# A change to a kernel

A Trainium2 kernel in raw Bass. Each change is traced through the code before it is run; then its result is given, and at the end why.

## The inputs

The reference program's inputs, by name, type and shape:

~~~text
x: float32 [8, 64, 256, 256]
L0_conv_mlp1_w: float32 [192, 64]
L0_conv_mlp1_b: float32 [192]
L0_conv_mlp2_w: float32 [64, 64]
L0_conv_mlp2_b: float32 [64]
L0_conv_sa1_w: float32 [64, 64]
L0_conv_sa2_w: float32 [128, 64]
L0_conv_bn_gamma: float32 [64]
L0_conv_bn_beta: float32 [64]
L1_conv_w1_real: float32 [64, 64, 32, 32]
L1_conv_w1_imag: float32 [64, 64, 32, 32]
L1_conv_w2_real: float32 [64, 64, 32, 32]
L1_conv_w2_imag: float32 [64, 64, 32, 32]
~~~

## The kernel

This version passes the check below. Parts that the changes do not touch are left out, as marked.

~~~python
from contextlib import ExitStack
import concourse.bass as bass
from concourse import mybir
import numpy as np
F32 = mybir.dt.float32
ACT = mybir.ActivationFunctionType
ALU = mybir.AluOpType
AX_X = mybir.AxisListType.X
P = 128
B, C, H, W = 8, 64, 256, 256
M1, M2 = 32, 32
NPIX = H * W
# ... lines 13 to 20 left out
MR = 2 * SP_
# ... lines 22 to 78 left out
def program(nc, x, w1m, b1m, w2m, b2m, sa1, sa2, gamma, beta, wr1, wi1, wr2, wi2, const, out):
    top = ExitStack()
    with top:
# ... lines 82 to 111 left out
        with ph:
# ... lines 113 to 148 left out
            with nc.Block() as block:
# ... lines 150 to 178 left out
                def _(act):
                    act.sem_inc(stat_act, 2)
                    act.sem_inc(edge_order, 1)
                    with act.Fori(0, B) as b:
                        k = 0
                        for t in range(NT):
# ... lines 185 to 198 left out
                            act.sem_inc(stat_act, 1)
                @block.vector
                def _(dve):
                    dve.sem_inc(stat_dve, 2)
# ... lines 203 to 361 left out
                    v.tensor_tensor(col[:, 13:14], k1, col[:, 1:2], ALU.mult).then_inc(prep, 1)
                    dve.wait_ge(prep, at_("Bneg"))
                    v.tensor_tensor(col[:, 14:15], col[:, 10:11], col[:, 13:14], ALU.subtract).then_inc(prep, 1)
                    dve.wait_ge(prep, at_("Bias"))
                    v.tensor_copy(params[:, 0:B, 1], col[:, 14:15].to_broadcast([P, B]))
                    v.tensor_copy(params[:, 0:B, 2], bank(4, B)).then_inc(prep, 1)
                    dve.wait_ge(prep, at_("npsum"))
                    v.tensor_scalar(sm[:, 31, :], sm[:, 21, :], float(NPIX), None, ALU.mult)
                    v.tensor_tensor(diag[:, :, :], ident[0:C, 0:C].unsqueeze(1).to_broadcast([C, B, C]),
                                    sm[0:C, 6, :].unsqueeze(2).to_broadcast([C, B, C]), ALU.mult).then_inc(prep, 1)
                    dve.wait_ge(prep, at_("td"))
                    for d, (edge, sg) in enumerate(((23, 2.0), (23, -2.0), (22, 2.0), (22, -2.0))):
                        last = v.scalar_tensor_tensor(out=td[:, d, :], in0=sm[:, edge, :], scalar=sg,
                                                      in1=sm[:, 31, :], op0=ALU.mult, op1=ALU.add)
                    last.then_inc(prep, 1)
                    dve.wait_ge(prep, at_("pool_copy"))
                    v.tensor_copy(asb[:, :], psum[0:B, 0:C]).then_inc(prep, 1)
                    dve.wait_ge(prep, at_("at"))
                    v.tensor_copy(at[:, :], bank(1, B, C)).then_inc(prep, 1)
                    dve.wait_ge(prep, at_("h0"))
                    v.tensor_copy(soft[:, 0, :], bank(3, C, B)).then_inc(prep, 1)
                    dve.wait_ge(prep, at_("hmax"))
                    v.tensor_tensor(soft[:, 5, :], bank(3, P, B)[:, C:P], soft[:, 0, :], ALU.max).then_inc(prep, 1)
                    dve.wait_ge(prep, at_("l0"))
                    v.tensor_tensor(soft[:, 1, :], soft[:, 0, :], soft[:, 5, :], ALU.subtract)
                    v.tensor_tensor(soft[:, 2, :], bank(3, P, B)[:, C:P], soft[:, 5, :], ALU.subtract).then_inc(prep, 1)
                    dve.wait_ge(prep, at_("esum"))
                    v.tensor_tensor(soft[:, 0, :], soft[:, 3, :], soft[:, 4, :], ALU.add).then_inc(prep, 1)
                    dve.wait_ge(prep, at_("rsum"))
                    v.reciprocal(soft[:, 5, :], soft[:, 0, :]).then_inc(prep, 1)
                    dve.wait_ge(prep, at_("bar"))
                    v.tensor_tensor(soft[:, 1, :], soft[:, 3, :], soft[:, 5, :], ALU.mult)
                    v.tensor_tensor(soft[:, 2, :], soft[:, 4, :], soft[:, 5, :], ALU.mult).then_inc(prep, 1)
                    dve.wait_ge(prep, at_("bart"))
                    v.tensor_copy(bart[:, :], bank(0, B)).then_inc(prep, 1)
                    dve.wait_ge(prep, at_("z"))
                    v.tensor_scalar(sm[:, 13, :], bank(1, B), b1c[:, :], None, ALU.add).then_inc(prep, 1)
                    dve.wait_ge(prep, at_("zb"))
                    v.tensor_tensor(sm[:, 14, :], sm[:, 13, :], bart[:, :], ALU.mult).then_inc(prep, 1)
                    dve.wait_ge(prep, at_("mask"))
                    v.tensor_tensor(mb[:, :, :], bart[:, :].unsqueeze(2).to_broadcast([P, B, NS]),
                                    dmask.unsqueeze(1).to_broadcast([P, B, NS]), ALU.mult).then_inc(prep, 1)
                    dve.wait_ge(prep, at_("w2s"))
                    v.tensor_tensor(w2s[:, :, :], bank(2).rearrange('p (b c) -> p b c', b=B),
                                    w2t[:, 0, :].unsqueeze(1).to_broadcast([P, B, C]), ALU.mult).then_inc(prep, 1)
                    dve.wait_ge(prep, at_("cb"))
                    v.tensor_scalar(sm[:, 15, :], bank(3, B), vec[:, 0:1], None, ALU.add).then_inc(prep, 1)
                    dve.wait_ge(prep, at_("cbr"))
                    v.tensor_tensor(params[:, 0:B, 3], sm[:, 15, :], r, ALU.mult).then_inc(prep, 1)
                    dve.wait_ge(prep, at_("rhs"))
                    for b in range(B):
                        last = v.tensor_tensor(rhs[:, b, :, :], w2s[:, b, :].unsqueeze(1).to_broadcast([P, NS, C]),
                                               mb[:, b, :].unsqueeze(2).to_broadcast([P, NS, C]), ALU.mult)
                    last.then_inc(prep, 1)
                    dve.wait_ge(prep, at_("wall"))
                    mats = psum[:, 0:B * 256].rearrange("p (b d o) -> p b d o", b=B, d=NS)
                    for b in range(B):
                        for half, slot, d in LAYOUT:
                            h = slice(half * C, (half + 1) * C)
                            v.tensor_scalar(wall[h, b, slot * C:(slot + 1) * C], mats[h, b, d, :],
                                            sm[h, 6, b:b + 1], None, ALU.mult)
        ph = ExitStack()
        with ph:
            NX = 4
            XT = [sb(ph, f"mix_x{i}", [P, MR + 1, PITCH]) for i in range(NX)]
            XC = [sb(ph, f"centred{i}", [P, SC]) for i in range(2)]
            G = [sb(ph, f"gated{i}", [P, SC]) for i in range(2)]
            XO = [sb(ph, f"mix_out{i}", [P, SC]) for i in range(2)]
            SQ = sb(ph, "square", [P, SC])
            one = sb(ph, "one", [P, MR + 1])
            wcur = [sb(ph, f"wcur{i}", [P, P]) for i in range(2)]
            pcur = [sb(ph, f"pcur{i}", [P, 6]) for i in range(2)]
            loaded = [sem(f"mix_loaded{i}") for i in range(NX)]
            stored = [sem(f"mix_stored{i}") for i in range(2)]
            one_set = sem("mix_one_set")
            doubled, padded, batch_ready = sem("mix_doubled"), sem("mix_padded"), sem("mix_batch_ready")
            xc_done, sig_done, conv_done, sq_done = (sem("mix_" + n) for n in ("xc", "sig", "conv", "sq"))
            g_dve, g_pool, h_done, o_done = (sem("mix_" + n) for n in ("g_dve", "g_pool", "h", "o"))
            NB = H // MR
            NI = 2 * NB
# ... lines 442 to 448 stand in the diff
                batch = NB // NX * 32 + edge
                return i * (2 * batch) + n // NB * batch + (t // NX + 1) * 32 + (edge if q == 0 or t == NB - 1 else 0)
            def iterations(engine, body):
                with engine.Fori(0, ITER - 1) as i:
                    body(i, False)
                body(ITER - 1, True)
            with nc.Block() as block:
                @block.sync
                def _(sp):
                    with sp.Fori(0, ITER) as i:
                        for n in range(NI):
                            ch = bass.ds((i * 2 + n // NB) * C, C)
                            t, xt = n % NB, XT[n % NX]
                            sp.wait_ge(conv_done, i * NI + n + 1)
                            sp.wait_ge(xc_done, i * NI + n + 1)
                            r0 = t * MR - 1
                            lo = max(r0, 0)
                            sp.dma_start(xt[0:C, lo - r0:MR // 2 + 1, 1:W + 1],
                                         x_rows[ch, lo:r0 + MR // 2 + 1, :]).then_inc(loaded[n % NX], 16)
                            hi = min(r0 + MR + 2, H)
                            sp.dma_start(xt[C:P, MR // 2:hi - r0 - 1, 0:W],
                                         x_rows[ch, r0 + 1 + MR // 2:hi, :]).then_inc(loaded[n % NX], 16)
                            if t == 0:
                                sp.dma_start(xt[0:C, 0:1, 1:W + 1], x_rows[ch, 0:1, :]).then_inc(loaded[n % NX], 16)
                            if t == NB - 1:
                                sp.dma_start(xt[C:P, MR:MR + 1, 0:W], x_rows[ch, H - 1:H, :]
                                             ).then_inc(loaded[n % NX], 16)
                    for k in range(2):
                        sp.wait_ge(stored[k], B * NB // 2 * 32 + 16)
                @block.gpsimd
                def _(pool):
                    nc.gpsimd.memset(one[:, :], 1.0).then_inc(one_set, 1)
                    pool.wait_ge(one_set, 1)
                    pool.sem_inc(g_pool, 1)
                    def pad(i, n):
                        pool.wait_ge(doubled, i * NI + n + 1)
                        for half, to, of in ((0, 0, 1), (1, W, W - 1)):
                            h = slice(half * C, (half + 1) * C)
                            last = nc.gpsimd.tensor_tensor(XT[n % NX][h, :, to], XT[n % NX][h, :, of],
                                                           one[h, :], ALU.mult)
                        last.then_inc(padded, 1)
                    pad(0, 0)
                    pad(0, 1)
# ... lines 492 to 498 stand in the diff
                                k = n % 2
                                pool.wait_ge(padded, NI * B // 2 if final and n + 2 >= NI else i * NI + n + 3)
                                pool.wait_ge(sig_done, i * NI + n + 1)
                                nc.gpsimd.tensor_tensor(G[k][:, :], XC[k][:, :], G[k][:, :],
                                                        ALU.mult).then_inc(g_pool, 1)
                    iterations(pool, body)
                @block.tensor
                def _(pe):
                    pe.sem_inc(conv_done, NX)
                    with pe.Fori(0, ITER) as i:
                        for n in range(NI):
                            j, k = n // NB, n % 2
                            if n % NB == 0:
                                pe.wait_ge(batch_ready, i * 2 + j + 1)
                            pe.wait_ge(padded, i * NI + n + 1)
                            pe.wait_ge(h_done, i * NI + n + 1)
                            for m in range(2):
                                for q in range(4):
                                    for par in range(2):
                                        r0 = 1 - m + par + q * 4
                                        last = nc.tensor.matmul(bank(k * 4 + q, 512, C, par * C),
                                                                wcur[j][:, m * C:(m + 1) * C],
                                                                XT[n % NX][:, r0:r0 + 3:2, m:m + W],
                                                                start=(m == 0), stop=(m == 1))
                            last.then_inc(conv_done, 1)
                @block.scalar
                def _(act):
                    act.sem_inc(sq_done, 2)
                    act.sem_inc(xc_done, NX)
                    for k in range(2):
                        act.sem_inc(stored[k], 16)
                    def gate(i, n):
                        j, k = n // NB % 2, n % 2
                        if n % NB == 0:
                            act.wait_ge(batch_ready, i * 2 + n // NB + 1)
                        act.wait_ge(padded, i * NI + n + 1)
                        act.wait_ge(o_done, i * NI + n + 1)
                        for half in range(2):
                            h = slice(half * C, (half + 1) * C)
                            last = nc.scalar.activation(
                                XC[k][h, :].rearrange("p (r w) -> p r w", w=W),
                                XT[n % NX][h, 1:MR:2, 1 - half:1 - half + W],
                                ACT.Identity, bias=pcur[j][h, 4:5])
                        last.then_inc(xc_done, 1)
                        act.wait_ge(xc_done, i * NI + NX + n + 1)
                        nc.scalar.activation(G[k][:, :], XC[k][:, :], ACT.Sigmoid,
                                             bias=pcur[j][:, 1:2], scale=pcur[j][:, 0:1]).then_inc(sig_done, 1)
                    gate(0, 0)
                    gate(0, 1)
                    def body(i, final):
                        for n in range(NI):
                            j, k, y0 = n // NB, n % 2, n % NB * SP_
                            act.wait_ge(o_done, i * NI + 2 + n + 1)
                            for par in range(2):
                                act.dma_start(x1_par[bass.ds((i * 2 + j) * C, C), y0:y0 + SP_, par, :],
                                              XO[k][par * C:(par + 1) * C, :].rearrange("p (r w) -> p r w", w=W)
                                              ).then_inc(stored[k], 16)
                            if not (final and n + 2 >= NI):
                                gate(i, n + 2)
                            act.wait_ge(sq_done, i * NI + n + 2)
                            nc.scalar.activation(SQ[:, :], XO[k][:, :], ACT.Square, bias=pcur[j][:, 4:5],
                                                 accum_out=sqs[:, bass.ds(i * NI + n, 1)]).then_inc(sq_done, 1)
                    iterations(act, body)
                @block.vector
                def _(dve):
                    def take(b, j):
                        nc.vector.tensor_copy(wcur[j][:, :], wall[:, bass.ds(b, 1), :].rearrange("p a k -> p (a k)"))
                        nc.vector.tensor_copy(pcur[j][:, 0:4], params[:, bass.ds(b, 1), :].rearrange("p a k -> p (a k)"))
                        nc.vector.tensor_scalar(pcur[j][:, 4:5],
                                                params[:, bass.ds(b, 1), 2:3].rearrange("p a k -> p (a k)"),
                                                -1.0, None, ALU.mult).then_inc(batch_ready, 1)
                    def double(i, n):
                        dve.wait_ge(loaded[n % NX], bytes_of(i, n))
                        xt, h = XT[n % NX], MR // 2
                        nc.vector.tensor_copy(xt[C:P, 0:h, 0:W], xt[0:C, 1:h + 1, 1:W + 1])
                        nc.vector.tensor_copy(xt[0:C, h + 1:MR + 1, 1:W + 1], xt[C:P, h:MR, 0:W]).then_inc(doubled, 1)
                    dve.sem_inc(h_done, 2)
                    dve.sem_inc(o_done, 2)
                    take(0, 0)
                    dve.wait_ge(batch_ready, 1)
                    double(0, 0)
                    double(0, 1)
                    def body(i, final):
                        for n in range(NI):
                            j, k = n // NB, n % 2
                            if not (final and n + 2 >= NI):
                                double(i, n + 2)
                            if not on_pool(n):
                                dve.wait_ge(sig_done, i * NI + n + 1)
                                nc.vector.tensor_tensor(G[k][:, :], XC[k][:, :], G[k][:, :],
                                                        ALU.mult).then_inc(g_dve, 1)
                            dve.wait_ge(conv_done, i * NI + NX + n + 1)
                            if on_pool(n):
                                dve.wait_ge(g_pool, i * NB + 1 + n // 2 + 1)
                            else:
                                dve.wait_ge(g_dve, i * NB + n // 2 + 1)
                            nc.vector.scalar_tensor_tensor(out=G[k][:, :], in0=psum[:, k * SC:(k + 1) * SC],
                                                           scalar=pcur[j][:, 3:4], in1=G[k][:, :],
                                                           op0=ALU.add, op1=ALU.mult).then_inc(h_done, 1)
                            dve.wait_ge(h_done, i * NI + 2 + n + 1)
                            dve.wait_ge(stored[k], i * (NB * 32) + n // 2 * 32 + 16)
                            dve.wait_ge(sq_done, i * NI + n + 1)
                            nc.vector.scalar_tensor_tensor(out=XO[k][:, :], in0=XC[k][:, :],
                                                           scalar=pcur[j][:, 2:3], in1=G[k][:, :],
                                                           op0=ALU.add, op1=ALU.add,
                                                           accum_out=sums[:, bass.ds(i * NI + n, 1)]
                                                           ).then_inc(o_done, 1)
                            if n % NB == NB // 2:
                                take(i * 2 + j + 1, 1 - j)
                                dve.wait_ge(batch_ready, i * 2 + j + 2)
                    iterations(dve, body)
        ph = ExitStack()
        with ph:
            T = table(ph, ["group"])
            sv = sb(ph, "norm2_values", [P, 10, B])
            n2_tab, n2 = sem("norm2_table"), sem("norm2_steps")
            with nc.Block() as block:
                @block.sync
                def _(sp):
                    sp.dma_start(*T["group"]).then_inc(n2_tab, 16)
                @block.tensor
                def _(pe):
                    pe.wait_ge(n2_tab, 16)
                    pe.wait_ge(n2, 2)
                    nc.tensor.matmul(bank(0, 2 * B), T["group"][0], sv[:, 2:4, :].rearrange("p a b -> p (a b)"),
                                     start=True, stop=True).then_inc(n2, 1)
                @block.scalar
                def _(act):
                    act.wait_ge(n2, 6)
                    nc.scalar.activation(sv[:, 7, :], sv[:, 6, :], ACT.Sqrt).then_inc(n2, 1)
                @block.vector
                def _(dve):
                    v = nc.vector
                    inv = 1.0 / (HALF * W)
                    v.reduce_sum(sv[:, 0, :], sums[:, :].rearrange("p (b n) -> p b n", b=B), axis=AX_X)
                    v.reduce_sum(sv[:, 1, :], sqs[:, :].rearrange("p (b n) -> p b n", b=B), axis=AX_X).then_inc(n2, 1)
                    dve.wait_ge(n2, 1)
                    v.scalar_tensor_tensor(out=sv[:, 2, :], in0=sv[:, 0, :], scalar=inv, in1=params[:, 0:B, 2],
                                           op0=ALU.mult, op1=ALU.subtract)
                    v.tensor_scalar(sv[:, 3, :], sv[:, 1, :], inv, None, ALU.mult).then_inc(n2, 1)
                    dve.wait_ge(n2, 3)
                    v.tensor_copy(sv[:, 4, :], bank(0, B))
                    v.tensor_tensor(sv[:, 9, :], params[:, 0:B, 2], bank(0, B), ALU.add).then_inc(n2, 1)
                    dve.wait_ge(n2, 4)
                    v.tensor_tensor(sv[:, 5, :], sv[:, 4, :], sv[:, 4, :], ALU.mult).then_inc(n2, 1)
                    dve.wait_ge(n2, 5)
                    v.scalar_tensor_tensor(out=sv[:, 6, :], in0=bank(0, 2 * B)[:, B:], scalar=EPS, in1=sv[:, 5, :],
                                           op0=ALU.add, op1=ALU.subtract).then_inc(n2, 1)
                    dve.wait_ge(n2, 7)
                    v.reciprocal(norm2[:, 0, :], sv[:, 7, :]).then_inc(n2, 1)
                    dve.wait_ge(n2, 8)
                    v.scalar_tensor_tensor(out=norm2[:, 1, :], in0=sv[:, 9, :], scalar=-float(NPIX),
                                           in1=norm2[:, 0, :], op0=ALU.mult, op1=ALU.mult)
        ph = ExitStack()
        with ph:
            T = table(ph, ["ident", "frow", "fcol"])
            ident = T["ident"][0]
            frow = T["frow"][0].rearrange("p (a m) -> p a m", a=2)
            fcol = T["fcol"][0].rearrange("p (a k m) -> p a k m", a=2, k=2)
            XW = [sb(ph, f"fwd_x{i}", [P, 2, CG, W]) for i in range(2)]
            ED = [[sb(ph, f"fwd_{n}{i}", [P, CG, W]) for n in ("sum", "diff")] for i in range(2)]
            RS = [sb(ph, f"fwd_rows{i}", [P, 512]) for i in range(2)]
            A = [sb(ph, f"fwd_cols{i}", [P, 2, 4 * NP, C]) for i in range(2)]
            XB = sb(ph, "fwd_modes", [C, 3, KX, M2])
            ncur = [sb(ph, f"ncur{i}", [P, 2]) for i in range(2)]
            tab, loaded = sem("fwd_tables"), [sem(f"fwd_loaded{i}") for i in range(2)]
            sum_done, diff_done = sem("fwd_sum"), sem("fwd_diff")
            row_done, row_out, tr_done, tr_out = (sem("fwd_" + n) for n in ("row", "row_out", "tr", "tr_out"))
            col_done, col_act, col_dve = (sem("fwd_" + n) for n in ("col", "col_act", "col_dve"))
            cur, neg_done, modes_stored, modes_free = (sem("fwd_" + n) for n in ("cur", "neg", "stored", "free"))
            NR = C // 2
            with nc.Block() as block:
                @block.sync
                def _(sp):
                    for n in ("ident", "frow", "fcol"):
                        sp.dma_start(*T[n]).then_inc(tab, 16)
                    with sp.Fori(0, B // 2) as i:
# ... lines 676 to 685 left out
                def _(pe):
                    pe.sem_inc(row_done, 8)
                    pe.sem_inc(tr_done, 2)
                    pe.sem_inc(col_done, 10)
# ... lines 690 to 750 left out
                def _(act):
                    act.sem_inc(row_out, 2)
                    act.sem_inc(col_act, 1)
# ... lines 754 to 769 left out
                def _(dve):
                    dve.sem_inc(tr_out, 2)
                    dve.sem_inc(col_dve, 1)
                    dve.sem_inc(sum_done, 2)
# ... lines 774 to 811 left out
                def _(pool):
                    pool.sem_inc(modes_free, 1)
                    pool.sem_inc(diff_done, 2)
                    with pool.Fori(0, B // 2) as i:
# ... lines 816 to 820 left out
                        for j in range(2):
# ... lines 822 to 830 left out
                            pool.sem_inc(modes_free, 1)
                    pool.wait_ge(modes_stored, B * 48)
        ph = ExitStack()
        with ph:
# ... lines 835 to 842 left out
            with nc.Block() as block:
# ... lines 844 to 856 left out
                def _(pe):
                    pe.sem_inc(mixed, 2)
# ... lines 859 to 874 left out
                def _(act):
                    act.sem_inc(out_act, 2)
                    for j in range(2):
                        act.sem_inc(stored[j], 16)
# ... lines 879 to 894 left out
                def _(dve):
                    dve.sem_inc(out_dve, 2)
# ... lines 897 to 905 left out
        with ph:
# ... lines 907 to 921 left out
            with nc.Block() as block:
# ... lines 923 to 944 left out
                def _(pe):
                    pe.sem_inc(row_done, 2 * NR)
                    pe.sem_inc(col_done, 2)
# ... lines 948 to 970 left out
                def _(act):
                    act.sem_inc(row_out, 2)
                    act.sem_inc(y_ready, 1)
# ... lines 974 to 986 left out
                def _(dve):
                    dve.sem_inc(added, 2)
# ... lines 989 to 998 left out
                def _(pool):
                    pool.sem_inc(x_free, NX)
                    with pool.Fori(0, B // 2) as i:
                        for G0 in range(2 * NG + 1):
# ... lines 1003 to 1007 left out
                            if G0 >= 1:
                                G1 = G0 - 1
                                pool.wait_ge(stored[G1 % NX], i * (2 * NG // NX * 32) + (G1 // NX + 1) * 32)
                                pool.sem_inc(x_free, 1)
# ... lines 1012 to 1032 left out
~~~

## The check

Each version is built for the chip and then run in the instruction-level simulator with its race detector on. The run must end, and the outputs must be finite and agree with the reference within bounds. A version can fail by a data race, a semaphore race, a deadlock, NaN or inf, wrong values, a read of memory that it has not written, or a refusal by the build. The simulator fills memory that was never written with NaN and refuses most reads of bytes that still belong to an earlier tile.

## Change 1, to the kernel above

~~~diff
--- before.py
+++ after.py
@@ -442,7 +442,7 @@
             ITER = B // 2
             x1_par = x1.rearrange("b c (r e) w -> (b c) r e w", e=2)
             def on_pool(n):
-                return n % 2 == 1
+                return False
             def bytes_of(i, n):
                 q, t = n % NX, n % NB
                 edge = 16 if q in (0, NX - 1) else 0
@@ -492,7 +492,7 @@
                     def body(i, final):
                         for n in range(NI):
                             if not (final and n + 2 >= NI):
-                                if on_pool(n - 1):
+                                if False:
                                     pool.wait_ge(g_pool, i * NB + 1 + n // 2)
                                 pad(i, n + 2)
                             if on_pool(n):
~~~

### Trace

1. The diff, hunk by hunk.
   - Hunk 1: `on_pool(n)` returns False. It touches the DVE branch around `G[k]`, `XC[k]`, `g_dve` and `g_pool`, and the Pool branch that multiplies into `G[k]`.
   - Hunk 2: `pool.wait_ge(g_pool, ...)` before `pad(i, n + 2)` becomes dead code. It touches `XT`, `padded` and `g_pool`.

2. Constants. `psum[:, k * SC:(k + 1) * SC]` matches four banks per k, `bank(k * 4 + q, 512, ...)`, so SC = 2048. With W = 256 that gives SP_ = 8, MR = 16, NB = 16, NI = 32 and ITER = 4.

3. Operands of the moved multiply. On Vector, `nc.vector.tensor_tensor(G[k][:, :], XC[k][:, :], G[k][:, :], ALU.mult)` is the instruction that even n already used. G[1] and XC[1] are SBUF tiles of the same shape as G[0] and XC[0], and both inputs start at partition 0. The operands are legal, and no new memory is taken.

4. Who writes its inputs? For n = 1, `gate(0, 1)` writes XC[1], waits on `xc_done`, writes G[1] by Sigmoid and increments `sig_done` to 2. DVE waits `sig_done >= 2` before the multiply. The inputs are ordered behind ScalarE's writes.

5. Does removing the Pool wait expose `pad`? `pad` waits `doubled >= i*NI + n + 1` for its own n, then reads and writes `XT[n % NX]` columns and reads `one`. It never touches G or XC. The removed wait covered a Pool write to G that no longer exists. Matmul and gate still wait on `padded`, whose one increment per tile is unchanged, with 2 up front and NI per iteration less the final two. This closes.

6. Can anything hang? The Pool's only `g_pool` increment is now the initial 1, and both `g_pool` waits sit under False conditions: the Pool one is `if False`, the DVE one is `if on_pool(n)`. DVE increments `g_dve` once per n, so its value is never below a threshold of `i * NB + n // 2 + 1`. `sig_done` for n + 2 is posted by gate after `o_done >= i*NI + n + 3`, which DVE supplies at tile n given the initial 2. No cycle appears.

7. Does the `g_dve` wait still cover the right multiply? The threshold is `i * NB + n // 2 + 1`, a count built for one increment every second n. Now each n increments:
   - i = 0, n = 0: the multiply brings `g_dve` to 1 and the wait is for 1. Covered.
   - i = 0, n = 1: the value before the multiply is 1 and after it 2; the wait is for 1. Already met by tile 0.
   - i = 0, n = 16: before 16, after 17; the wait is for 9.
   - i = 3, n = 31: before 127, after 128; the wait is for 64.
   From n = 1 onward the wait says nothing about the current multiply.

8. Does another wait between the two instructions order them? Between the multiply and `nc.vector.scalar_tensor_tensor(out=G[k][:, :], in0=psum..., in1=G[k][:, :], ...)` stands only `dve.wait_ge(conv_done, i * NI + NX + n + 1)`. TensorE posts `conv_done` after `batch_ready`, `padded` and `h_done >= i*NI + n + 1`. At n = 1 that `h_done` value is 2, met by the initial increments alone; in general it refers to tile n - 2. None of these follows the current multiply. `double(i, n + 2)` stands before the multiply, so no DVE instruction lies between the two.

9. Does Vector queue order suffice? The second instruction reads all 2048 columns of G[1] that the first one writes, and overwrites them too. The Trainium skill's VectorE page says the DRAIN does not make a same-engine read-after-write safe: without a semaphore, the writer's tail was read stale. The pair is therefore an unordered read-after-write and write-after-write on G[k].

10. Later uses of G. `h_done >= i*NI + 2 + n + 1` with two initial increments names exactly this tile's scalar_tensor_tensor, so the XO step is ordered behind it. ScalarE's next Sigmoid into G[k] waits for `o_done`, which follows. These close, so only the multiply-to-add pair is open.

11. Weighing. The gap occurs at i = 0, n = 1 on every schedule, because the threshold was already met before the multiply was issued. No hang or illegal operand precedes it, and a race detector should report it before stale values could reach an output comparison. The forecast is a data race on G[1], inside DVE's own stream.

Verdict before the run: it fails with a data race (chance of passing: 4 in 100).

### Result

The version failed with a data race.

~~~text
RaceCondition: Single-core race (core 0)
READ(gated1) without proper synchronization with prior op WRITE(gated1) which is DVE instruction #641, but this READ is only synchronized with DVE instructions through #637.
Prior Instruction I-3843 : DVE TensorTensor wait:S[mix_sig]>=R[DVE_tmp_3840] out=[dt.float32@gated1_set:[[2048, 128], [1, 2048]]] in=[dt.float32@centred1_set:[[2048, 128], [1, 2048]], dt.float32@gated1_set:[[2048, 128], [1, 2048]]] op=AluOpType.mult  update:S[mix_g_dve]++1
Current Instruction I-3848 : DVE TensorScalarPtr wait:S[mix_g_dve]>=R[DVE_tmp_3815] out=[dt.float32@gated1_set:[[2048, 128], [1, 2048]]] in=[dt.float32@psum_set+2048:[[4096, 128], [1, 2048]], dt.float32@pcur0_set+3:[[6, 128], [1, 1]], dt.float32@gated1_set:[[2048, 128], [1, 2048]]] op0=AluOpType.add reverse0=False op1=AluOpType.mult reverse1=False apply_transpose=False is_tensor_scalar_addr=False is_scalar_tensor_tensor=True is_tensor_tensor_scan=False negate_second_output=False  update:S[mix_h]++1
~~~

## Trying a fix

Steps 7 to 9 hold. The READ of gated1 by I-3848 waits on mix_g_dve with the threshold `i * NB + n // 2 + 1`, synchronized through #637, so the multiply I-3843, DVE #641, is not covered. The repair must count one increment for every n.

~~~diff
--- before.py
+++ after.py
@@ -592,5 +592,5 @@
                                 dve.wait_ge(g_pool, i * NB + 1 + n // 2 + 1)
                             else:
-                                dve.wait_ge(g_dve, i * NB + n // 2 + 1)
+                                dve.wait_ge(g_dve, i * NI + n + 1)
                             nc.vector.scalar_tensor_tensor(out=G[k][:, :], in0=psum[:, k * SC:(k + 1) * SC],
                                                            scalar=pcur[j][:, 3:4], in1=G[k][:, :],
~~~

Before tile n's multiply `g_dve` stands at i * NI + n, so the new threshold is reached only by that multiply: 2 at n = 1, and 128 at i = 3, n = 31. The increment precedes the wait in the same stream, so no hang follows. The remaining risk is an ordering that the removed Pool waits on `padded` and `g_pool` supplied. Yet `pad` is fed by `doubled`, and tile reuse passes through `conv_done` and `xc_done`, which both follow `padded`. Chance of passing: 94 in 100.

The patched version passed the check.

The run confirms that counting one `g_dve` increment for each n orders the add behind its own multiply, and that no second fault shows in the simulator; the patched version was not run on a chip. This cures the fault without undoing any line of the change, and it adds no wait. The run did not test alone the removal of the Pool waits on `g_pool` and `padded`. `pool.sem_inc(g_pool, 1)` is now a harmless leftover.

## Why change 1 failed

The deciding rule is the checker's: on Vector, an instruction's place in its engine's queue does not order its read behind an earlier write; a counted completion does. The Trainium skill's VectorE page agrees that the DRAIN does not make such a read safe, but its stale cases are a `[P,1]` statistic and a writer's tail. Before the change, odd n multiplied on Pool and the `g_pool` threshold named that very multiply.

The trace in hindsight. The forecast was right. Step 7 decided it, by comparing `g_dve` before the multiply with the threshold, and step 8 ruled out `conv_done` as a substitute. Step 2 inferred SP_ = 8 without its left-out definition; the 2048 columns in the message agree with its SC. Step 5 holds as far as the patched version's run can show, since in the loop body that run has no Pool wait before `pad` beyond `doubled`. It stays open whether a chip reads stale data in this pattern.

To carry over. When a change makes a semaphore count more increments than before, as when work moves onto another engine, recompute each threshold on that semaphore, and compare it with the value that can be reached without the producer's own increment.
